# Attention working buffers of the layers block merged into one allocation that the combine stage inherits, with x and s preloaded into it and the combine pipeline rewritten around it

A Trainium2 kernel in raw Bass, reviewed for correctness before it was run.

## The reference

~~~python
import numpy as np
import jax
import jax.numpy as jnp
def _softmax(x, axis=-1):
    return jax.nn.softmax(x, axis=axis)
def _gelu(x):
    return jax.nn.gelu(x, approximate=True)
def _silu(x):
    return jax.nn.silu(x)
def _sigmoid(x):
    return jax.nn.sigmoid(x)
def _layernorm(x, axis=-1, eps=1e-05):
    m = jnp.mean(x, axis=axis, keepdims=True)
    v = jnp.var(x, axis=axis, keepdims=True)
    return (x - m) / jnp.sqrt(v + eps)
def _scatter_add(tgt, idx, src, axis=0):
    return tgt.at[idx].add(src)
def _segment_sum(src, seg, n):
    return jax.ops.segment_sum(src, seg, n)
kernel_name = 'mk_recurrent_d1_jaxref_r4_60df3b'
def setup_inputs(seed: int=0):
    np.random.seed(seed)
    _w = jnp.asarray
    def _L0_attn_setup():
        import jax, jax.numpy as jnp
        import numpy as np
        def _rope_cos_sin(m, d, dtype=jnp.float32):
            i = jnp.arange(d // 2, dtype=dtype)
            theta = jnp.power(jnp.asarray(10000.0, dtype), -2.0 * (i - 1.0) / d)
            pos = jnp.arange(m, dtype=dtype)
            ang = pos[:, None] * theta[None, :]
            return (jnp.cos(ang), jnp.sin(ang))
        def _rotate(t, cos, sin):
            te = t[..., 0::2]
            to = t[..., 1::2]
            re = te * cos + to * sin
            ro = -te * sin + to * cos
            return jnp.stack((re, ro), axis=-1).reshape(t.shape)
        key = jax.random.key(seed)
        k1, k2, k3, k4 = jax.random.split(key, 4)
        b, m, d = (4, 512, 256)
        scale = 1.0 / np.sqrt(d)
        return {'x': jax.random.normal(k1, (b, m, d), dtype=jnp.float32), 'w_q': jax.random.normal(k2, (d, d), dtype=jnp.float32) * scale, 'w_k': jax.random.normal(k3, (d, d), dtype=jnp.float32) * scale, 'w_v': jax.random.normal(k4, (d, d), dtype=jnp.float32) * scale}
    _L0_attn_in = _L0_attn_setup()
    def _L0_ffn_setup():
        import jax, jax.numpy as jnp
        import numpy as np
        DIM = 256
        DEPTH = 2
        HEADS = 8
        DIM_HEAD = 64
        WINDOW = 128
        INNER = HEADS * DIM_HEAD
        HID = int(DIM * 4 * 2 / 3)
        B, N = (2, 2048)
        QK_SCALE = 8.0
        def shift_token(t):
            t1, t2 = jnp.split(t, 2, axis=-1)
            t2 = jnp.pad(t2, ((0, 0), (1, 0), (0, 0)))[:, :-1]
            return jnp.concatenate([t1, t2], axis=-1)
        def l2norm(t):
            return t / jnp.clip(jnp.linalg.norm(t, axis=-1, keepdims=True), 1e-12)
        def rotate_half(x):
            x1, x2 = jnp.split(x, 2, axis=-1)
            return jnp.concatenate([-x2, x1], axis=-1)
        def rotary_xpos(q, k):
            n = q.shape[-2]
            half_idx = jnp.arange(0, DIM_HEAD, 2, dtype=jnp.float32)
            inv_freq = 1.0 / 10000.0 ** (half_idx / DIM_HEAD)
            t = jnp.arange(n, dtype=jnp.float32)
            freqs = t[:, None] * inv_freq[None, :]
            freqs = jnp.concatenate([freqs, freqs], axis=-1)
            base = (half_idx + 0.4 * DIM_HEAD) / (1.4 * DIM_HEAD)
            power = (t - n // 2) / float(WINDOW // 2)
            scale = base[None, :] ** power[:, None]
            scale = jnp.concatenate([scale, scale], axis=-1)
            cos, sin = (jnp.cos(freqs), jnp.sin(freqs))
            q = q * cos * scale + rotate_half(q) * sin * scale
            k = k * cos / scale + rotate_half(k) * sin / scale
            return (q, k)
        def local_attention(q, k, v):
            b, h, n, d = q.shape
            w = n // WINDOW
            bq = q.reshape(b, h, w, WINDOW, d) * QK_SCALE
            bk = k.reshape(b, h, w, WINDOW, d)
            bv = v.reshape(b, h, w, WINDOW, d)
            def look_around(t):
                p = jnp.pad(t, ((0, 0), (0, 0), (1, 0), (0, 0), (0, 0)))
                return jnp.concatenate([p[:, :, :w], p[:, :, 1:]], axis=3)
            bk, bv = (look_around(bk), look_around(bv))
            bt = jnp.arange(n).reshape(w, WINDOW)
            btp = jnp.pad(bt, ((1, 0), (0, 0)), constant_values=-1)
            btk = jnp.concatenate([btp[:w], btp[1:]], axis=1)
            sim = jnp.einsum('bhwid,bhwjd->bhwij', bq, bk)
            i = bt[:, :, None]
            j = btk[:, None, :]
            mask = (i < j) | (i > j + WINDOW) | (j == -1)
            sim = jnp.where(mask, -jnp.finfo(sim.dtype).max, sim)
            attn = jax.nn.softmax(sim, axis=-1)
            out = jnp.einsum('bhwij,bhwjd->bhwid', attn, bv)
            return out.reshape(b, h, n, d)
        def _layer(x, wqkv, qs, ksc, wo, lg, lb, w1, b1, w2, b2):
            b, n, _ = x.shape
            h = shift_token(x)
            qkv = h @ wqkv
            q, k, v = jnp.split(qkv, 3, axis=-1)
            to_heads = lambda t: t.reshape(b, n, HEADS, DIM_HEAD).transpose(0, 2, 1, 3)
            q, k, v = (to_heads(q), to_heads(k), to_heads(v))
            q = l2norm(q) * qs
            k = l2norm(k) * ksc
            q, k = rotary_xpos(q, k)
            o = local_attention(q, k, v)
            o = o.transpose(0, 2, 1, 3).reshape(b, n, INNER)
            x = x + o @ wo
            h = shift_token(x)
            mu = h.mean(-1, keepdims=True)
            var = h.var(-1, keepdims=True)
            h = (h - mu) / jnp.sqrt(var + 1e-05) * lg + lb
            h = h @ w1 + b1
            a, g = jnp.split(h, 2, axis=-1)
            h = a * jax.nn.gelu(g, approximate=False)
            x = x + h @ w2 + b2
            return x
        key = jax.random.key(seed)
        ks = jax.random.split(key, 6)
        return {'x': jax.random.normal(ks[0], (B, N, DIM), jnp.float32), 'wqkv': jax.random.normal(ks[1], (DEPTH, DIM, 3 * INNER), jnp.float32) * 0.02, 'q_scale': jnp.ones((DEPTH, DIM_HEAD), jnp.float32), 'k_scale': jnp.ones((DEPTH, DIM_HEAD), jnp.float32), 'wo': jax.random.normal(ks[2], (DEPTH, INNER, DIM), jnp.float32) * 0.02, 'ln_g': jnp.ones((DEPTH, DIM), jnp.float32), 'ln_b': jnp.zeros((DEPTH, DIM), jnp.float32), 'w1': jax.random.normal(ks[3], (DEPTH, DIM, 2 * HID), jnp.float32) * 0.02, 'b1': jnp.zeros((DEPTH, 2 * HID), jnp.float32), 'w2': jax.random.normal(ks[4], (DEPTH, HID, DIM), jnp.float32) * 0.02, 'b2': jnp.zeros((DEPTH, DIM), jnp.float32)}
    _L0_ffn_in = _L0_ffn_setup()
    _d = {'L0_attn_x': _L0_attn_in['x'], 'L0_attn_w_q': _L0_attn_in['w_q'], 'L0_attn_w_k': _L0_attn_in['w_k'], 'L0_attn_w_v': _L0_attn_in['w_v'], 'L0_ffn_wqkv': _L0_ffn_in['wqkv'], 'L0_ffn_q_scale': _L0_ffn_in['q_scale'], 'L0_ffn_k_scale': _L0_ffn_in['k_scale'], 'L0_ffn_wo': _L0_ffn_in['wo'], 'L0_ffn_ln_g': _L0_ffn_in['ln_g'], 'L0_ffn_ln_b': _L0_ffn_in['ln_b'], 'L0_ffn_w1': _L0_ffn_in['w1'], 'L0_ffn_b1': _L0_ffn_in['b1'], 'L0_ffn_w2': _L0_ffn_in['w2'], 'L0_ffn_b2': _L0_ffn_in['b2']}
    _x0 = _d['L0_attn_x']
    _d['L0_attn_x'] = jax.random.normal(jax.random.fold_in(jax.random.key(seed), 1), (8, 512, 256), dtype=_x0.dtype)
    del _x0
    return _d
def reference(L0_attn_x, L0_attn_w_q, L0_attn_w_k, L0_attn_w_v, L0_ffn_wqkv, L0_ffn_q_scale, L0_ffn_k_scale, L0_ffn_wo, L0_ffn_ln_g, L0_ffn_ln_b, L0_ffn_w1, L0_ffn_b1, L0_ffn_w2, L0_ffn_b2):
    def _L0_attn_ref(x, w_q, w_k, w_v):
        import jax, jax.numpy as jnp
        import numpy as np
        def _rope_cos_sin(m, d, dtype=jnp.float32):
            i = jnp.arange(d // 2, dtype=dtype)
            theta = jnp.power(jnp.asarray(10000.0, dtype), -2.0 * (i - 1.0) / d)
            pos = jnp.arange(m, dtype=dtype)
            ang = pos[:, None] * theta[None, :]
            return (jnp.cos(ang), jnp.sin(ang))
        def _rotate(t, cos, sin):
            te = t[..., 0::2]
            to = t[..., 1::2]
            re = te * cos + to * sin
            ro = -te * sin + to * cos
            return jnp.stack((re, ro), axis=-1).reshape(t.shape)
        b, m, d = x.shape
        q = jnp.einsum('bmd,ed->bme', x, w_q)
        k = jnp.einsum('bmd,ed->bme', x, w_k)
        v = jnp.einsum('bmd,ed->bme', x, w_v)
        cos, sin = _rope_cos_sin(m, d, x.dtype)
        q_rot = _rotate(q, cos, sin)
        k_rot = _rotate(k, cos, sin)
        scores = jnp.einsum('bqd,bkd->bqk', q_rot, k_rot) / jnp.sqrt(jnp.asarray(d, x.dtype))
        causal = jnp.tril(jnp.ones((m, m), dtype=bool))
        scores = jnp.where(causal[None], scores, jnp.asarray(-jnp.inf, scores.dtype))
        attn = jax.nn.softmax(scores, axis=-1)
        return jnp.einsum('bqk,bkd->bqd', attn, v)
    def _L0_ffn_ref(x, wqkv, q_scale, k_scale, wo, ln_g, ln_b, w1, b1, w2, b2):
        import jax, jax.numpy as jnp
        import numpy as np
        DIM = 256
        DEPTH = 2
        HEADS = 8
        DIM_HEAD = 64
        WINDOW = 128
        INNER = HEADS * DIM_HEAD
        HID = int(DIM * 4 * 2 / 3)
        B, N = (2, 2048)
        QK_SCALE = 8.0
        def shift_token(t):
            t1, t2 = jnp.split(t, 2, axis=-1)
            t2 = jnp.pad(t2, ((0, 0), (1, 0), (0, 0)))[:, :-1]
            return jnp.concatenate([t1, t2], axis=-1)
        def l2norm(t):
            return t / jnp.clip(jnp.linalg.norm(t, axis=-1, keepdims=True), 1e-12)
        def rotate_half(x):
            x1, x2 = jnp.split(x, 2, axis=-1)
            return jnp.concatenate([-x2, x1], axis=-1)
        def rotary_xpos(q, k):
            n = q.shape[-2]
            half_idx = jnp.arange(0, DIM_HEAD, 2, dtype=jnp.float32)
            inv_freq = 1.0 / 10000.0 ** (half_idx / DIM_HEAD)
            t = jnp.arange(n, dtype=jnp.float32)
            freqs = t[:, None] * inv_freq[None, :]
            freqs = jnp.concatenate([freqs, freqs], axis=-1)
            base = (half_idx + 0.4 * DIM_HEAD) / (1.4 * DIM_HEAD)
            power = (t - n // 2) / float(WINDOW // 2)
            scale = base[None, :] ** power[:, None]
            scale = jnp.concatenate([scale, scale], axis=-1)
            cos, sin = (jnp.cos(freqs), jnp.sin(freqs))
            q = q * cos * scale + rotate_half(q) * sin * scale
            k = k * cos / scale + rotate_half(k) * sin / scale
            return (q, k)
        def local_attention(q, k, v):
            b, h, n, d = q.shape
            w = n // WINDOW
            bq = q.reshape(b, h, w, WINDOW, d) * QK_SCALE
            bk = k.reshape(b, h, w, WINDOW, d)
            bv = v.reshape(b, h, w, WINDOW, d)
            def look_around(t):
                p = jnp.pad(t, ((0, 0), (0, 0), (1, 0), (0, 0), (0, 0)))
                return jnp.concatenate([p[:, :, :w], p[:, :, 1:]], axis=3)
            bk, bv = (look_around(bk), look_around(bv))
            bt = jnp.arange(n).reshape(w, WINDOW)
            btp = jnp.pad(bt, ((1, 0), (0, 0)), constant_values=-1)
            btk = jnp.concatenate([btp[:w], btp[1:]], axis=1)
            sim = jnp.einsum('bhwid,bhwjd->bhwij', bq, bk)
            i = bt[:, :, None]
            j = btk[:, None, :]
            mask = (i < j) | (i > j + WINDOW) | (j == -1)
            sim = jnp.where(mask, -jnp.finfo(sim.dtype).max, sim)
            attn = jax.nn.softmax(sim, axis=-1)
            out = jnp.einsum('bhwij,bhwjd->bhwid', attn, bv)
            return out.reshape(b, h, n, d)
        def _layer(x, wqkv, qs, ksc, wo, lg, lb, w1, b1, w2, b2):
            b, n, _ = x.shape
            h = shift_token(x)
            qkv = h @ wqkv
            q, k, v = jnp.split(qkv, 3, axis=-1)
            to_heads = lambda t: t.reshape(b, n, HEADS, DIM_HEAD).transpose(0, 2, 1, 3)
            q, k, v = (to_heads(q), to_heads(k), to_heads(v))
            q = l2norm(q) * qs
            k = l2norm(k) * ksc
            q, k = rotary_xpos(q, k)
            o = local_attention(q, k, v)
            o = o.transpose(0, 2, 1, 3).reshape(b, n, INNER)
            x = x + o @ wo
            h = shift_token(x)
            mu = h.mean(-1, keepdims=True)
            var = h.var(-1, keepdims=True)
            h = (h - mu) / jnp.sqrt(var + 1e-05) * lg + lb
            h = h @ w1 + b1
            a, g = jnp.split(h, 2, axis=-1)
            h = a * jax.nn.gelu(g, approximate=False)
            x = x + h @ w2 + b2
            return x
        for l in range(DEPTH):
            x = _layer(x, wqkv[l], q_scale[l], k_scale[l], wo[l], ln_g[l], ln_b[l], w1[l], b1[l], w2[l], b2[l])
        return x
    x = L0_attn_x
    xn = _layernorm(x, axis=-1)
    s = _L0_attn_ref(xn, L0_attn_w_q, L0_attn_w_k, L0_attn_w_v)
    g = _silu(_L0_ffn_ref(xn, L0_ffn_wqkv, L0_ffn_q_scale, L0_ffn_k_scale, L0_ffn_wo, L0_ffn_ln_g, L0_ffn_ln_b, L0_ffn_w1, L0_ffn_b1, L0_ffn_w2, L0_ffn_b2))
    x = x + s * g
    return x
_drawn_inputs = setup_inputs
def setup_inputs(seed=0):
    import zlib
    import numpy as np
    out = dict(_drawn_inputs(seed))
    spreads = {'L0_ffn_q_scale': (1.0, 0.6),
     'L0_ffn_k_scale': (1.0, 0.6),
     'L0_ffn_ln_g': (1.0, 0.6),
     'L0_ffn_ln_b': (0.0, 0.8),
     'L0_ffn_b1': (0.0, 0.8),
     'L0_ffn_b2': (0.0, 2.0)}
    factors = {'L0_ffn_wqkv': 7.236, 'L0_ffn_wo': 7.031, 'L0_ffn_w1': 8.0, 'L0_ffn_w2': 8.0}
    for name, (base, spread) in spreads.items():
        noise = np.random.default_rng([zlib.crc32(name.encode()), seed]).standard_normal(out[name].shape)
        drawn = base * np.exp(spread * noise) if base else spread * noise
        out[name] = jnp.asarray(drawn.astype(out[name].dtype))
    for name, factor in factors.items():
        out[name] = (out[name] * factor).astype(out[name].dtype)
    return out
~~~

## The kernel before

This version passed the check below.

Parts that the change does not touch are left out, as marked.

~~~python
from contextlib import ExitStack
import numpy as np
import concourse.bass as bass
from concourse import mybir
ALU = mybir.AluOpType
ACT = mybir.ActivationFunctionType
AX = mybir.AxisListType
F32 = mybir.dt.float32
F32R = mybir.dt.float32r
BF16 = mybir.dt.bfloat16
P = 128
B, N, D = 8, 512, 256
TT = N // P
KD = D // P
HEADS, DH = 8, 64
INNER = HEADS * DH
HID = int(D * 4 * 2 / 3)
HFULL = HID // P
HREM = HID - HFULL * P
HT = HFULL + 1
W1T = 2 * HFULL + 1
GATE0 = 64
LAYERS = 2
QK_SCALE = 8.0
EPS = 1e-5
XW = 2 * (N + 4)
X1 = N + 4
NLE = "natural_log_exp_and_others"
def ge(engine, sem, value):
    if not isinstance(value, int) or value > 0:
        engine.wait_ge(sem, value)
def at(ap, i):
    return ap[:, bass.ds(i, 1)]
def x_view(xT, b):
    return xT[:, bass.ds(b, 1), 0:2 * X1].rearrange("p b (k c) -> p (b k) c", k=KD)[:, :, 0:N]
def h_view(xT, b):
    return xT[:, bass.ds(b, 1), 0:2 * (X1 - 1)].rearrange("p b (k c) -> p (b k) c", k=KD)[:, :, 0:N]
def spread(ap, n):
# ... lines 39 to 47 left out
class Weights:
    def __init__(self, ctx, nc, io):
        def sb(name, shape, dt=F32):
            return ctx.enter_context(nc.sbuf_tensor("w_" + name, shape, dt))
# ... lines 52 to 67 left out
        self.S = {n: ctx.enter_context(nc.semaphore("w_" + n)) for n in names}
# ... lines 69 to 83 left out
    def load_small(self, sp, scl, scls):
# ... lines 85 to 87 left out
        for l in range(LAYERS):
# ... lines 89 to 96 left out
            for dst, n in ((self.gcol, "ln_g"), (self.bcol, "ln_b"), (self.b2col, "b2")):
                sp.dma_start(dst[:, l, :], io[n][l].rearrange("(k p) -> p k", p=P), allow_slow_non_contiguous=True).then_inc(small, 16)
            b1 = io["b1"][l]
            for s in range(2):
# ... lines 101 to 104 left out
    SMALL = 16 * (1 + LAYERS * (2 + 2 * 3 + 3 + 4))
# ... lines 106 to 115 left out
    def low_w1(self, dve, layer, stage, k):
        dve.wait_ge(self.S["w1_hi"], KD * layer + k + 1)
        dve.scalar_tensor_tensor(out=self.w1_lo[:, k, :], in0=stage[:, k, :], scalar=self.gcol[:, layer, k:k + 1],
                                 in1=self.w1_hi[:, k, :].bitcast(F32), op0=ALU.mult, op1=ALU.subtract).then_inc(self.S["w1_lo"], 1)
    def b1_products(self, pe, layer, stage, ps):
        pe.wait_ge(self.S["w1_in"], 64 * (layer + 1))
        pe.wait_ge(self.S["small"], self.SMALL)
# ... lines 123 to 125 left out
        last.then_inc(self.S["b1_ps"], 1)
    def b1_columns(self, dve, layer, ps):
        dve.wait_ge(self.S["b1_ps"], layer + 1)
        dve.tensor_tensor(self.b1col[:, layer, :], ps[:, 0:W1T], self.b1raw[:, layer, :], ALU.add).then_inc(self.S["b1_sb"], 1)
def attention_block(nc, io, W, xT, ident, identb, epsc):
    ctx = ExitStack()
    with ctx:
        def sb(name, shape, dt=F32):
            return ctx.enter_context(nc.sbuf_tensor(name, shape, dt))
        def pb(name):
            return ctx.enter_context(nc.psum_tensor(name, [P, 512], F32))
        def sem(name):
            return ctx.enter_context(nc.semaphore("a_" + name))
        QKW = 2 * D
# ... lines 140 to 162 left out
        V = sb("a_v", [P, TT, D])
        QK = sb("a_qk", [P, 2 * KD, N])
        Pr = sb("a_p", [P, TT, N])
        PT = sb("a_pt", [P, TT, N])
# ... lines 167 to 170 left out
        O = sb("a_o", [P, TT, D])
# ... lines 172 to 179 left out
        S = {n: sem(n) for n in names}
# ... lines 181 to 185 left out
        TILES = 2 * TT
# ... lines 187 to 191 left out
        WS = W.S
        @block.sync
        def _(sp):
            sp.dma_start(x_in[:, :, :], x_v[0]).then_inc(S["x_in0"], 16)
            for j, w in enumerate(("wq", "wk", "wv")):
                sp.dma_start(wraw[:, KD * j:KD * (j + 1), :], io[w].rearrange("(k p) d -> p k d", p=P)).then_inc(S["w_in"], 16)
# ... lines 198 to 208 left out
            def step(i, front, back):
                if front and not (isinstance(i, int) and i == B - 1):
                    ge(sp, S["xn"], i + 1)
                    sp.dma_start(at(x_in[:, :, :].unsqueeze(1), 0), x_v[bass.ds(i + 1, 1)].rearrange("b p t d -> p b t d")).then_inc(S["x_in0"], 16)
                if back:
                    ge(sp, S["o_sb"], TT * i)
                    sp.dma_start(s_v[bass.ds(i - 1, 1)].rearrange("b p t d -> p b t d"), O[:, :, :].unsqueeze(1)).then_inc(S["out_dma"], 16)
            step(0, True, False)
            with sp.Fori(1, B - 1) as i:
# ... lines 218 to 223 left out
        def _(pool):
            pool.wait_ge(S["c_in"], 48)
            pool.wait_ge(WS["small"], W.SMALL)
            for l in range(LAYERS):
                for tab, s in ((W.cosT, scl), (W.sinT, scls)):
                    rows = tab[:, l].rearrange("p t j d -> p t (j d)")
                    pool.tensor_tensor(rows, rows, s[:, l].rearrange("p j d -> p (j d)").unsqueeze(1).broadcast_to([P, TT, 2 * DH]), ALU.mult).then_inc(WS["tabs"], 1)
            def step(i, front, back):
                if front:
                    for t in range(TT):
# ... lines 234 to 237 left out
                        tab = sinT[:, t, :].rearrange("p (c s) -> p c s", s=2).unsqueeze(1).broadcast_to([P, 2, D // 2, 2])
                        pool.tensor_tensor(dst[:, :, :, 0], src[:, :, :, 1], tab[:, :, :, 0], ALU.mult).then_inc(S["t2_done"], 1)
                        pool.tensor_tensor(dst[:, :, :, 1], src[:, :, :, 0], tab[:, :, :, 1], ALU.mult).then_inc(S["t2_done"], 1)
            pipeline(pool, step)
        @block.scalar
        def _(act):
# ... lines 244 to 249 left out
            def proj(i, t):
                n = TILES * i + t
                ge(act, S["proj_ps"], n + 1)
                if t < TT:
                    ge(act, S["rot_done"], TT * i + t - 1)
                    act.activation(raw[:, t % 2, :], ring[t % 2][:, :], ACT.Copy).then_inc(S["proj_sb"], 1)
                else:
                    act.activation(V[:, t - TT, :], ring[t % 2][:, 0:D], ACT.Copy).then_inc(S["proj_sb"], 1)
# ... lines 258 to 317 left out
        def _(dve):
# ... lines 319 to 324 left out
            def norm(i):
                ge(dve, S["x_in0"], 16 * (i + 1))
                for t in range(TT):
                    dve.bn_stats(stats[:, t, :], x_in[:, t, :]).then_inc(S["bn"], 1)
                ge(dve, S["bn"], TT * (i + 1))
                dve.memset(spare[:, :], 0.0)
# ... lines 331 to 345 left out
            def rotate(i, t):
                ge(dve, S["proj_sb"], TILES * i + t + 1)
                r = rot[:, t, :].rearrange("p (q d) -> p q d", q=2)
                tab = cosT[:, t, :].unsqueeze(1).broadcast_to([P, 2, D])
                dve.tensor_tensor(r, raw[:, t % 2, :].rearrange("p (q d) -> p q d", q=2), tab, ALU.mult).then_inc(S["t1_done"], 1)
                ge(dve, S["t1_done"], TT * i + t + 1)
                ge(dve, S["t2_done"], 2 * (TT * i + t + 1))
                dve.tensor_tensor(rot[:, t, :], rot[:, t, :], t2[:, t % 2, :], ALU.add).then_inc(S["rot_done"], 1)
            def maxima(i, t):
                n = TT * (i - 1) + t + 1
                ge(dve, S["s_ps"], n)
                dve.reduce_max(mx[:, t:t + 1], psS[t % 2][:, 0:(t + 1) * P], AX.X).then_inc(S["m_red"], 1)
                ge(dve, S["m_red"], n)
                dve.tensor_scalar(nb[:, t:t + 1], mx[:, t:t + 1], -scale, None, ALU.mult).then_inc(S["m_bias"], 1)
            def inverse(i, t):
                ge(dve, S["exp_done"], TT * (i - 1) + t + 1)
                dve.reciprocal(rinv[:, t:t + 1], sums[:, t:t + 1]).then_inc(S["rinv_done"], 1)
            def p_copy(i, t):
                w = (t + 1) * P
                ge(dve, S["pT_ps"], TT * (i - 1) + t + 1)
                dve.tensor_copy(PT[:, t, 0:w], psP[t % 2][:, 0:w]).then_inc(S["pT_sb"], 1)
            def step(i, front, back):
                if front:
# ... lines 369 to 407 left out
        def _(pe):
# ... lines 409 to 440 left out
            def qk_transposes(i, t):
                ge(pe, S["rot_done"], TT * i + t + 1)
                ge(pe, S["qkT_sb"], TT * i + t)
                for a in range(2 * KD):
                    last = pe.transpose(psT[:, a * P:(a + 1) * P], rot[:, t, a * P:(a + 1) * P], ident[:, :])
                last.then_inc(S["qkT_ps"], 1)
            def scores(i, t):
                w = (t + 1) * P
                ge(pe, S["qkT_sb"], TT * i)
                if t >= 2:
                    ge(pe, S["exp_done"], TT * (i - 1) + t - 1)
                pe.matmul(psS[t % 2][:, 0:w], identb[:, :], maskT[:, N - w:N], start=True, stop=False)
                for k in range(KD):
                    last = pe.matmul(psS[t % 2][:, 0:w], QK[:, k, t * P:(t + 1) * P], QK[:, KD + k, 0:w], start=False, stop=(k == KD - 1))
                last.then_inc(S["s_ps"], 1)
            def p_transposes(i, t):
# ... lines 457 to 459 left out
                for k in range(t + 1):
                    last = pe.transpose(psP[t % 2][:, k * P:(k + 1) * P], Pr[:, t, k * P:(k + 1) * P], ident[:, :])
                last.then_inc(S["pT_ps"], 1)
            def values(i, t):
# ... lines 464 to 478 left out
                if front:
                    project(i, 0)
                if back:
                    scores(i, 2)
                    p_transposes(i, 1)
                    values(i, 0)
                if front:
                    project(i, 1)
                if back:
                    scores(i, 3)
                    p_transposes(i, 2)
                    values(i, 1)
                if front:
                    project(i, 2)
                if back:
                    p_transposes(i, 3)
                    values(i, 2)
                if front:
                    project(i, 3)
                if back:
                    values(i, 3)
                if not front:
                    W.b1_products(pe, 0, stage1, psT)
                if front:
                    for t in range(TT):
                        qk_transposes(i, t)
                    for t in range(TT, 2 * TT):
                        project(i, t)
            pipeline(pe, step)
def layers_block(nc, io, W, xT, ident, identb, ones, epsc):
    ctx = ExitStack()
    with ctx:
        def sb(name, shape, dt=F32):
            return ctx.enter_context(nc.sbuf_tensor("l_" + name, shape, dt))
        def pb(name, n=1):
            return ctx.enter_context(nc.psum_tensor("l_" + name, [P, 512 * n], F32))
        def sem(name):
            return ctx.enter_context(nc.semaphore("l_" + name))
        QKW = 2 * INNER
        wq_hi, wq_lo, w1_hi, w1_lo, wo, w2 = W.wq_hi, W.wq_lo, W.w1_hi, W.w1_lo, W.wo, W.w2
        b1col, b2col = W.b1col, W.b2col
        cosT, sinT, maskT = W.cosT, W.sinT, W.maskT
        raw = sb("raw", [P, 2, QKW])
        Pr = raw
        tmp = sb("tmp", [P, 2, QKW])
        sq, t2 = tmp[:, 0, :], tmp[:, 1, :]
        OT = tmp[:, :, :].rearrange("p a (b c) -> p (a b) c", c=N)
        rot = sb("rot", [P, TT, QKW])
        PT = rot
        ssq = sb("ssq", [P, TT, 2 * HEADS])
        lnq = sb("lnq", [P, TT, 2 * HEADS])
        rn = sb("rn", [P, TT, 2 * HEADS])
        sc8 = sb("sc8", [P, TT, HEADS])
        nsc8 = sb("nsc8", [P, TT, HEADS])
        hhi = sb("hhi", [P, KD, N], F32R)
        hlo = sb("hlo", [P, KD, N], F32R)
        FW = sb("FW", [P, 6, N])
        stage1 = FW[:, :, :].rearrange("p a b -> p (a b)")[:, 0:KD * W1T * P].rearrange("p (k n) -> p k n", k=KD)
        dF, sqF, G = FW[:, 0:2, :], FW[:, 2:4, :], FW[:, 4:6, :]
        fhi = sb("fhi", [P, KD, N], F32R)
        flo = sb("flo", [P, KD, N], F32R)
        rstdF = sb("rstdF", [P, N])
        U = sb("U", [P, HT, N])
        QT = sb("QT", [P, 2, INNER // P, N])
        stage = QT[:, :, :, :].rearrange("p a b c -> p (a b c)")[:, 0:KD * 3 * INNER].rearrange("p (k n) -> p k n", k=KD)
        KT = sb("KT", [P, INNER // P, N])
        V = sb("V", [P, TT, INNER])
        mx = sb("mx", [P, 2, TT])
        nb = sb("nb", [P, 2, TT])
        sums = sb("sums", [P, 2, TT])
        rinv = sb("rinv", [P, 2, TT])
        ring = [pb("ring0"), pb("ring1")]
        psS = pb("psS", 2)
        psP = pb("psP", 2)
        psF = pb("psF", 2)
        scores_of = (psS, psF)
        down_of = (psP[:, 0:N], psS[:, 0:N])
        hidden_of = ((psF[:, 0:N], psF[:, N:2 * N]), (ring[0][:, :], ring[1][:, :]))
        names = ("h_ready zeroed "
                 "h_hi h_lo proj_ps proj_sb sq_done ssq_done t1_done t2_done rot_done clamped lnq_done rn_done "
                 "k_scaled sc_done qT_ps qT_sb kT_ps kT_sb s_ps m_red m_bias exp_done rinv_done p_done pT_ps "
                 "pT_sb0 pT_sb1 o_ps o_sb wo_ps x_attn mean_ps d_done sqF_done var_ps lnF_done rstdF_done hn_done "
                 "f_hi f_lo w1_ps gelu_done u_done w2_ps x_ffn").split()
        S = {n: sem(n) for n in names}
        start_at_zero(nc, S.values())
        WS = W.S
        block = ctx.enter_context(nc.Block())
        def heads_of(ap, n):
            return ap.rearrange("p (h d) -> p h d", h=n)
        def pipeline(e, step):
            step(0, 0, None)
            with e.Fori(1, B) as i:
                step(i, 0, 0)
            step(B, 1, 0)
            with e.Fori(B + 1, 2 * B) as i:
                step(i, 1, 1)
            step(2 * B, None, 1)
        @block.sync
        def _(sp):
            sp.wait_ge(S["s_ps"], HEADS * B)
            W.load_wqkv(sp, 1, stage)
            sp.wait_ge(S["wo_ps"], B)
            W.load_wo(sp, 1)
            W.load_w1(sp, 1, stage1)
            sp.wait_ge(S["w2_ps"], KD * B)
            W.load_w2(sp, 1)
        @block.gpsimd
        def _(pool):
            def rotate(i, t, l):
                ge(pool, S["proj_sb"], 3 * (TT * i + t) + 2)
                ge(pool, S["rot_done"], TT * i + t)
                for j in range(2):
                    src = raw[:, t % 2, j * INNER:(j + 1) * INNER].rearrange("p (h s d) -> p h s d", h=HEADS, s=2)
                    dst = t2[:, j * INNER:(j + 1) * INNER].rearrange("p (h s d) -> p h s d", h=HEADS, s=2)
                    tab = sinT[:, l, t, j, :].rearrange("p (s d) -> p s d", s=2)
                    for s in range(2):
                        pool.tensor_tensor(dst[:, :, s, :], src[:, :, 1 - s, :],
                                           tab[:, s, :].unsqueeze(1).broadcast_to([P, HEADS, DH // 2]), ALU.mult).then_inc(S["t2_done"], 1)
            def scale_k(i, t):
                n = TT * i + t + 1
                ge(pool, S["rot_done"], n)
                ge(pool, S["rn_done"], n)
                kr = heads_of(rot[:, t, INNER:QKW], HEADS)
                pool.tensor_tensor(kr, kr, along(rn[:, t, HEADS:2 * HEADS], DH), ALU.mult).then_inc(S["k_scaled"], 1)
            def step(i, la, lf):
                attn, ffn = la is not None, lf is not None
                turn = attn and ffn and la != lf
                def normalize():
                    ge(pool, S["rstdF_done"], i)
                    pool.tensor_tensor(dF, dF, rstdF[:, :].unsqueeze(1).broadcast_to([P, KD, N]), ALU.mult).then_inc(S["hn_done"], 1)
                if ffn and la != lf:
                    normalize()
                    pool.wait_ge(S["hn_done"], i)
                if attn and la != lf:
                    ge(pool, WS["wq_lo"], KD * (la + 1))
                    pool.memset(QT[DH:P, 0, :, :], 0.0)
                    pool.memset(QT[0:DH, 1, :, :], 0.0).then_inc(S["zeroed"], 1)
                    pool.wait_ge(S["zeroed"], la + 1)
                if attn:
# ... lines 618 to 628 left out
                if attn:
                    rotate(i, 3, la)
                    scale_k(i, 3)
                    for h in range(HEADS):
                        ge(pool, S["rinv_done"], HEADS * i + h + 1)
                        pr = Pr[:, h % 2, :].rearrange("p (t c) -> p t c", t=TT)
                        pool.tensor_tensor(pr[:, 0, P:2 * P], pr[:, 0, P:2 * P], rinv[:, h % 2, 0:1].broadcast_to([P, P]), ALU.mult)
                        pool.tensor_tensor(pr[:, 1:TT, :], pr[:, 1:TT, :], along(rinv[:, h % 2, 1:TT], 2 * P), ALU.mult).then_inc(S["p_done"], 1)
            pipeline(pool, step)
        @block.scalar
        def _(act):
            act.preload_act_table_set(NLE)
            def copies(i, t):
                for c in range(3):
                    n = 3 * (TT * i + t) + c
                    ge(act, S["proj_ps"], n + 1)
                    if c == 0 and t >= 2:
                        ge(act, S["rot_done"], TT * i + t - 1)
                    dst = raw[:, t % 2, c * INNER:(c + 1) * INNER] if c < 2 else V[:, t, :]
                    act.activation(dst, ring[(t + c) % 2][:, :], ACT.Copy).then_inc(S["proj_sb"], 1)
                    if c == 1:
                        ge(act, S["proj_sb"], n + 1)
                        ge(act, S["ssq_done"], TT * i + t)
                        act.activation(sq, raw[:, t % 2, :], ACT.Square).then_inc(S["sq_done"], 1)
                ge(act, S["clamped"], TT * i + t + 1)
                act.activation(lnq[:, t, :], ssq[:, t, :], ACT.Ln).then_inc(S["lnq_done"], 1)
                ge(act, S["lnq_done"], TT * i + t + 1)
                act.activation(rn[:, t, :], lnq[:, t, :], ACT.Exp, scale=-0.5).then_inc(S["rn_done"], 1)
            def high(b, n):
                ge(act, S["proj_ps"], 3 * TT * (n - 1))
                act.activation(hhi[:, :, :], h_view(xT, b), ACT.Copy).then_inc(S["h_hi"], 1)
            def q_evac(i, t):
                ge(act, S["qT_ps"], TT * i + t + 1)
# ... lines 662 to 676 left out
            def p_evac(i, h):
                ge(act, S["pT_ps"], HEADS * i + h + 1)
                act.activation(PT[:, h % 2, 0:512], psP[:, 0:512], ACT.Copy).then_inc(S["pT_sb0"], 1)
            def softmax(i, h):
                ge(act, S["m_bias"], HEADS * i + h + 1)
# ... lines 682 to 688 left out
            def step(i, la, lf):
# ... lines 690 to 731 left out
                if attn:
                    act.preload_act_table_set(NLE)
                    high((i + 1) % B, i + 2)
                    for h in range(HEADS + 3):
# ... lines 736 to 739 left out
                        if turn and 4 <= h < 4 + KD:
                            act.wait_ge(S["w1_ps"], HT * B)
                            W.high_w1(act, 1, stage1, h - 4)
                        if h >= 3 and h % 2 == 0:
# ... lines 744 to 749 left out
        def _(dve):
            dve.memset(U[:, HFULL, :], 0.0)
            def rotate(i, t, l):
                n = TT * i + t
                ge(dve, S["sq_done"], n + 1)
                dve.tensor_reduce(ssq[:, t, :], sq.rearrange("p (h d) -> p h d", d=DH), AX.X, ALU.add).then_inc(S["ssq_done"], 1)
                ge(dve, S["ssq_done"], n + 1)
                dve.tensor_scalar(ssq[:, t, :], ssq[:, t, :], 1e-24, None, ALU.max).then_inc(S["clamped"], 1)
# ... lines 758 to 763 left out
                ge(dve, S["t2_done"], 4 * (n + 1))
                dve.tensor_tensor(rot[:, t, :], rot[:, t, :], t2, ALU.add).then_inc(S["rot_done"], 1)
            def gated(i, j, l):
                u = i - 1
                ge(dve, S["gelu_done"], HT * u + j + 1)
                gate, value = hidden_of[j % 2]
                if j < HFULL:
                    dve.scalar_tensor_tensor(out=U[:, j, :], in0=value, scalar=b1col[:, l, j:j + 1], in1=G[:, j % 2, :],
                                             op0=ALU.add, op1=ALU.mult).then_inc(S["u_done"], 1)
                else:
                    dve.scalar_tensor_tensor(out=U[0:HREM, j, :], in0=gate[0:HREM, :], scalar=b1col[0:HREM, l, 2 * HFULL:W1T],
                                             in1=G[0:HREM, j % 2, :], op0=ALU.add, op1=ALU.mult).then_inc(S["u_done"], 1)
            def low(b, n):
                ge(dve, S["h_hi"], n)
                dve.tensor_tensor(hlo[:, :, :], h_view(xT, b), hhi[:, :, :].bitcast(F32), ALU.subtract).then_inc(S["h_lo"], 1)
            def add_ffn(i, c, l):
                ge(dve, S["w2_ps"], KD * (i - 1) + c + 1)
                xk = xT[:, bass.ds(i - 1 - B * l, 1), c * X1:c * X1 + N]
                dve.scalar_tensor_tensor(out=xk, in0=down_of[c].unsqueeze(1), scalar=b2col[:, l, c:c + 1], in1=xk,
                                         op0=ALU.add, op1=ALU.add).then_inc(S["x_ffn"], 1)
            def k_evac(i, t):
                ge(dve, S["kT_ps"], TT * i + t + 1)
                dve.tensor_copy(KT[:, :, t * P:(t + 1) * P], psS[:, 512:1024].rearrange("p (a c) -> p a c", c=P)).then_inc(S["kT_sb"], 1)
            def step(i, la, lf):
                attn, ffn = la is not None, lf is not None
# ... lines 789 to 812 left out
                if attn:
                    k_evac(i, 3)
                    ge(dve, S["rn_done"], TT * (i + 1))
                    dve.tensor_scalar(sc8[:, :, :], rn[:, :, 0:HEADS], QK_SCALE, None, ALU.mult)
                    dve.tensor_scalar(nsc8[:, :, :], rn[:, :, 0:HEADS], -QK_SCALE, None, ALU.mult).then_inc(S["sc_done"], 1)
                if ffn:
                    for j in range(1, HT):
# ... lines 820 to 827 left out
                else:
                    ge(dve, S["sc_done"], i + 1)
                    for h in range(HEADS + 2):
                        ps = scores_of[h % 2]
                        if h < HEADS:
                            n = HEADS * i + h + 1
                            ge(dve, S["s_ps"], n)
                            dve.reduce_max(mx[:, h % 2, 0:1], ps[:, P:2 * P], AX.X)
                            dve.reduce_max(mx[:, h % 2, 1:TT], ps[:, 2 * P:].rearrange("p (t c) -> p t c", c=2 * P), AX.X).then_inc(S["m_red"], 1)
                            ge(dve, S["m_red"], n)
                            dve.tensor_tensor(nb[:, h % 2, :], mx[:, h % 2, :], nsc8[:, :, h], ALU.mult).then_inc(S["m_bias"], 1)
                        if h >= 2:
                            ge(dve, S["pT_ps"], HEADS * i + h - 1)
                            dve.tensor_copy(PT[:, h % 2, 512:896], psP[:, 512:896]).then_inc(S["pT_sb1"], 1)
                        if h < HEADS:
                            ge(dve, S["exp_done"], HEADS * i + h + 1)
# ... lines 844 to 850 left out
                if attn:
                    ge(dve, S["wo_ps"], i + 1)
                    for k in range(KD):
                        xk = xT[:, bass.ds(i - B * la, 1), k * X1:k * X1 + N]
                        dve.tensor_tensor(xk, xk, psP[:, k * N:(k + 1) * N].unsqueeze(1), ALU.add).then_inc(S["x_attn"], 1)
                    if turn:
                        W.b1_columns(dve, 1, psF)
                    ge(dve, S["x_attn"], KD * (i + 1))
                    dve.tensor_scalar(dF, h_view(xT, i - B * la), 1.0, None, ALU.mult).then_inc(S["h_ready"], 1)
            low(0, 1)
            pipeline(dve, step)
        @block.tensor
        def _(pe):
# ... lines 864 to 957 left out
            def output(i):
                for a in range(INNER // P):
                    ge(pe, S["o_sb"], HEADS // 2 * i + a + 1)
                    for c in range(KD):
                        last = pe.matmul(psP[:, c * N:(c + 1) * N], wo[:, a, c * P:(c + 1) * P], OT[:, a, :],
                                         start=(a == 0), stop=(a == INNER // P - 1))
                last.then_inc(S["wo_ps"], 1)
            def step(i, la, lf):
                attn, ffn = la is not None, lf is not None
# ... lines 967 to 970 left out
                if turn:
                    pe.wait_ge(WS["wq_lo"], KD * LAYERS)
                if attn:
                    project(i, 0)
# ... lines 975 to 990 left out
                if ffn:
                    for j in range(1, HT):
                        hidden(i, j, attn)
                if attn and la != lf:
# ... lines 995 to 997 left out
                if ffn:
                    ge(pe, S["x_attn"], KD * i)
                    down(i, 0, range(HT))
                if attn:
                    for h in range(1, HEADS + 3):
                        if h < HEADS:
                            scores(i, h)
                        if 2 <= h < HEADS + 2:
                            if ffn and h == HEADS:
                                ge(pe, S["exp_done"], HEADS * i + HEADS - 1)
                                down(i, 1, range(0, 2))
                            if ffn and h == HEADS + 1:
                                down(i, 1, range(2, HT))
                            p_transposes(i, h - 2, ffn)
                        if h >= 3:
                            values(i, h - 3)
                    if turn:
                        pe.wait_ge(WS["wo_in"], 16 * LAYERS)
                    output(i)
                    if turn:
                        ge(pe, S["exp_done"], HEADS * (i + 1))
                        W.b1_products(pe, 1, stage1, psF)
                        pe.wait_ge(WS["w1_lo"], KD * LAYERS)
                        pe.wait_ge(WS["w2_in"], 32 * LAYERS)
                else:
                    down(i, 1, range(HT))
            pe.wait_ge(WS["wq_lo"], KD)
            pe.wait_ge(WS["w1_lo"], KD)
            pe.wait_ge(WS["wo_in"], 16)
            pe.wait_ge(WS["w2_in"], 32)
            pipeline(pe, step)
def combine_block(nc, io, xT, ident):
    ctx = ExitStack()
    with ctx:
        def sb(name, shape, dt=F32):
            return ctx.enter_context(nc.sbuf_tensor("c_" + name, shape, dt))
        x_in = sb("x", [P, 2, TT, D])
        s_in = sb("s", [P, 2, TT, D])
        E = sb("e", [P, 2, TT, D])
        O = sb("o", [P, 2, TT, D])
        yT = sb("yT", [P, 2, KD, N])
        ps = [ctx.enter_context(nc.psum_tensor(f"c_ps{j}", [P, TT, D], F32)) for j in range(2)]
        names = "yT x_in0 x_in1 tr silu prod sum out0 out1".split()
        S = {n: ctx.enter_context(nc.semaphore("c_" + n)) for n in names}
        start_at_zero(nc, S.values())
        block = ctx.enter_context(nc.Block())
        x_v = io["x"].rearrange("b (t p) d -> b p t d", p=P)
        s_v = io["s"].rearrange("b (t p) d -> b p t d", p=P)
        o_v = io["out"].rearrange("b (t p) d -> b p t d", p=P)
        def pairs(e, body):
            for par in range(2):
                body(0, par)
            with e.Fori(1, B // 2) as i:
                for par in range(2):
                    body(i, par)
        @block.sync
        def _(sp):
            def load(i, par):
                b = 2 * i + par
                ge(sp, S["sum"], b - 1)
                for dst, src in ((x_in, x_v), (s_in, s_v)):
                    sp.dma_start(at(dst, par), src[bass.ds(b, 1)].rearrange("b p t d -> p b t d")).then_inc(S[f"x_in{par}"], 16)
            pairs(sp, load)
        @block.gpsimd
        def _(pool):
            def body(i, par):
                b = 2 * i + par
                ge(pool, S["silu"], b + 1)
                ge(pool, S[f"x_in{par}"], 32 * (i + 1))
                pool.tensor_tensor(E[:, par], E[:, par], s_in[:, par], ALU.mult).then_inc(S["prod"], 1)
            pairs(pool, body)
        @block.scalar
        def _(act):
            def store(i, par):
                b = 2 * i + par
                ge(act, S["sum"], b + 1)
                act.dma_start(o_v[bass.ds(b, 1)].rearrange("b p t d -> p b t d"), at(O, par)).then_inc(S[f"out{par}"], 16)
            def silu(i, par):
                b = 2 * i + par
                ge(act, S["tr"], b + 1)
                ge(act, S["sum"], b - 1)
                act.activation(E[:, par], ps[par][:, :, :], ACT.Silu).then_inc(S["silu"], 1)
            for par in range(2):
                silu(0, par)
            with act.Fori(1, B // 2) as i:
                for par in range(2):
                    store(i - 1, par)
                    silu(i, par)
            for par in range(2):
                store(B // 2 - 1, par)
            act.wait_ge(S["out0"], 16 * (B // 2))
            act.wait_ge(S["out1"], 16 * (B // 2))
        @block.vector
        def _(dve):
            def copy(i, par):
                b = 2 * i + par
                ge(dve, S["tr"], b - 1)
                dve.tensor_scalar(yT[:, par], x_view(xT, b), 1.0, None, ALU.mult).then_inc(S["yT"], 1)
            def add_x(i, par):
                b = 2 * i + par
                ge(dve, S["prod"], b + 1)
                ge(dve, S[f"out{par}"], 16 * i)
                dve.tensor_tensor(O[:, par], E[:, par], x_in[:, par], ALU.add).then_inc(S["sum"], 1)
            copy(0, 0)
            copy(0, 1)
            add_x(0, 0)
            add_x(0, 1)
            with dve.Fori(1, B // 2) as i:
                copy(i, 0)
                copy(i, 1)
                add_x(i, 0)
                add_x(i, 1)
        @block.tensor
        def _(pe):
            def body(i, par):
                b = 2 * i + par
                ge(pe, S["yT"], b + 1)
                ge(pe, S["silu"], b - 1)
                for t in range(TT):
                    for k in range(KD):
                        last = pe.transpose(ps[par][:, t, k * P:(k + 1) * P], yT[:, par, k, t * P:(t + 1) * P], ident[:, :])
                last.then_inc(S["tr"], 1)
            pairs(pe, body)
def build(nc, io):
    with ExitStack() as ctx:
        xT = ctx.enter_context(nc.sbuf_tensor("xT", [P, B, XW], F32))
        ident = ctx.enter_context(nc.sbuf_tensor("ident", [P, P], F32))
        identb = ctx.enter_context(nc.sbuf_tensor("identb", [P, P], BF16))
        ones = ctx.enter_context(nc.sbuf_tensor("ones", [P, P], F32))
        epsc = ctx.enter_context(nc.sbuf_tensor("eps", [P, 1], F32))
        id_in = ctx.enter_context(nc.semaphore("id_in"))
        id_bf = ctx.enter_context(nc.semaphore("id_bf"))
        with nc.Block() as block:
            @block.sync
            def _(sp):
                sp.dma_start(ident[:, :], io["ident"]).then_inc(id_in, 16)
                sp.wait_ge(id_in, 16)
            @block.vector
            def _(dve):
                dve.memset(ones[:, :], 1.0 / D)
                dve.memset(epsc[:, :], EPS)
                dve.memset(xT[:, :, X1 - 1], 0.0)
                dve.wait_ge(id_in, 16)
                dve.tensor_copy(identb[:, :], ident[:, :]).then_inc(id_bf, 1)
                dve.wait_ge(id_bf, 1)
        W = Weights(ctx, nc, io)
        attention_block(nc, io, W, xT, ident, identb, epsc)
        layers_block(nc, io, W, xT, ident, identb, ones, epsc)
        combine_block(nc, io, xT, ident)
def shape_constants():
    f = np.float32
    i = np.arange(D // 2, dtype=f)
    theta = np.power(f(10000.0), f(-2.0) * (i - f(1.0)) / f(D)).astype(f)
    pos = np.arange(N, dtype=f)
    ang = pos[:, None] * theta[None, :]
    c, s = np.cos(ang).astype(f), np.sin(ang).astype(f)
    acos = np.repeat(c, 2, axis=1)
    asin = np.stack((s, -s), axis=-1).reshape(N, D)
    half = np.arange(0, DH, 2, dtype=f)
    inv = (f(1.0) / np.power(f(10000.0), half / f(DH))).astype(f)
    fr = pos[:, None] * inv[None, :]
    fr = np.concatenate([fr, fr], axis=-1)
    base = (half + f(0.4 * DH)) / f(1.4 * DH)
    power = (pos - f(N // 2)) / f(P // 2)
    xs = np.power(base[None, :], power[:, None]).astype(f)
    xs = np.concatenate([xs, xs], axis=-1)
    c, s = np.cos(fr).astype(f), np.sin(fr).astype(f)
    sign = np.concatenate([-np.ones(DH // 2, f), np.ones(DH // 2, f)])
    fcos = np.stack([c * xs, c / xs], axis=1)
    fsin = np.stack([s * xs * sign, s / xs * sign], axis=1)
    def rows(a):
        return np.ascontiguousarray(a.reshape(TT, P, *a.shape[1:]).swapaxes(0, 1).astype(f))
    q, k = np.arange(P)[:, None], np.arange(P)[None, :]
    own = np.where(k <= q, f(0), f(-3e38))
    prev = np.where(k >= q, f(0), f(-3e38))
    amask = np.concatenate([np.zeros((P, N - P), f), own], axis=1)
    fmask = np.concatenate([prev, own], axis=1)
    return dict(acos=rows(acos), asin=rows(asin), fcos=rows(fcos), fsin=rows(fsin), amask=amask, fmask=fmask, ident=np.eye(P, dtype=f))
NAMES = dict(x="L0_attn_x", wq="L0_attn_w_q", wk="L0_attn_w_k", wv="L0_attn_w_v", wqkv="L0_ffn_wqkv", q_scale="L0_ffn_q_scale",
             k_scale="L0_ffn_k_scale", wo="L0_ffn_wo", ln_g="L0_ffn_ln_g", ln_b="L0_ffn_ln_b", w1="L0_ffn_w1", b1="L0_ffn_b1",
             w2="L0_ffn_w2", b2="L0_ffn_b2")
def kernel(**inputs):
    import ml_dtypes
    import concourse.bacc as _bacc
    from concourse.bass_utils import run_bass_kernel_spmd as _run
    nc = _bacc.Bacc("TRN2", target_bir_lowering=False, num_devices=1)
    arrays, io = {}, {}
# ... lines 1185 to 1188 left out
    for key, a in arrays.items():
        io[key[3:]] = nc.dram_tensor(key, a.shape, mybir.dt.from_np(a.dtype), kind="ExternalInput").ap()
    io["s"] = nc.dram_tensor("scratch_s", (B, N, D), F32, kind="Internal").ap()
    io["out"] = nc.dram_tensor("out_dram", (B, N, D), F32, kind="ExternalOutput").ap()
    build(nc, io)
    r = _run(nc, [arrays], core_ids=[0])
    return r.results[0]["out_dram"]
~~~

## The change

The layers block now carves its attention buffers out of one `att` tensor and its feed-forward buffers out of one `ffn_buf`. Once the last output projection is done, the attention space is dead, so the sync engine loads all of `x` and `s` there while the last feed-forward step still runs. The combine stage then runs in the same allocations and PSUM banks, adds into `x` in place, stores from there, and skews its vector stream so that each copy is issued ahead of the previous pair's add.

~~~diff
--- before.py
+++ after.py
@@ -505,10 +505,10 @@
                     for t in range(TT, 2 * TT):
                         project(i, t)
             pipeline(pe, step)
 def layers_block(nc, io, W, xT, ident, identb, ones, epsc):
-    ctx = ExitStack()
-    with ctx:
+    ctx, stack = ExitStack(), ExitStack()
+    with ctx, stack:
         def sb(name, shape, dt=F32):
             return ctx.enter_context(nc.sbuf_tensor("l_" + name, shape, dt))
         def pb(name, n=1):
             return ctx.enter_context(nc.psum_tensor("l_" + name, [P, 512 * n], F32))
@@ -517,33 +517,37 @@
         QKW = 2 * INNER
         wq_hi, wq_lo, w1_hi, w1_lo, wo, w2 = W.wq_hi, W.wq_lo, W.w1_hi, W.w1_lo, W.wo, W.w2
         b1col, b2col = W.b1col, W.b2col
         cosT, sinT, maskT = W.cosT, W.sinT, W.maskT
-        raw = sb("raw", [P, 2, QKW])
+        att = sb("att", [P, 2, B * TT * D])
+        def part(half, quarter, quarters=1):
+            return att[:, half, quarter * 2 * QKW:(quarter + quarters) * 2 * QKW]
+        raw = part(0, 0).rearrange("p (a c) -> p a c", a=2)
         Pr = raw
-        tmp = sb("tmp", [P, 2, QKW])
+        tmp = part(0, 1).rearrange("p (a c) -> p a c", a=2)
         sq, t2 = tmp[:, 0, :], tmp[:, 1, :]
         OT = tmp[:, :, :].rearrange("p a (b c) -> p (a b) c", c=N)
-        rot = sb("rot", [P, TT, QKW])
+        rot = part(1, 0, 2).rearrange("p (a c) -> p a c", a=TT)
         PT = rot
         ssq = sb("ssq", [P, TT, 2 * HEADS])
         lnq = sb("lnq", [P, TT, 2 * HEADS])
         rn = sb("rn", [P, TT, 2 * HEADS])
         sc8 = sb("sc8", [P, TT, HEADS])
         nsc8 = sb("nsc8", [P, TT, HEADS])
         hhi = sb("hhi", [P, KD, N], F32R)
         hlo = sb("hlo", [P, KD, N], F32R)
-        FW = sb("FW", [P, 6, N])
+        ffn_buf = sb("ffn", [P, 6 + HT, N])
+        FW = ffn_buf[:, 0:6, :]
         stage1 = FW[:, :, :].rearrange("p a b -> p (a b)")[:, 0:KD * W1T * P].rearrange("p (k n) -> p k n", k=KD)
         dF, sqF, G = FW[:, 0:2, :], FW[:, 2:4, :], FW[:, 4:6, :]
         fhi = sb("fhi", [P, KD, N], F32R)
         flo = sb("flo", [P, KD, N], F32R)
         rstdF = sb("rstdF", [P, N])
-        U = sb("U", [P, HT, N])
-        QT = sb("QT", [P, 2, INNER // P, N])
+        U = ffn_buf[:, 6:6 + HT, :]
+        QT = part(1, 2, 2).rearrange("p (a b c) -> p a b c", a=2, b=INNER // P)
         stage = QT[:, :, :, :].rearrange("p a b c -> p (a b c)")[:, 0:KD * 3 * INNER].rearrange("p (k n) -> p k n", k=KD)
-        KT = sb("KT", [P, INNER // P, N])
-        V = sb("V", [P, TT, INNER])
+        KT = part(0, 2).rearrange("p (b c) -> p b c", b=INNER // P)
+        V = part(0, 3).rearrange("p (t c) -> p t c", t=TT)
         mx = sb("mx", [P, 2, TT])
         nb = sb("nb", [P, 2, TT])
         sums = sb("sums", [P, 2, TT])
         rinv = sb("rinv", [P, 2, TT])
@@ -561,9 +565,11 @@
                  "f_hi f_lo w1_ps gelu_done u_done w2_ps x_ffn").split()
         S = {n: sem(n) for n in names}
         start_at_zero(nc, S.values())
         WS = W.S
-        block = ctx.enter_context(nc.Block())
+        xs = att[:, :, :].rearrange("p j (b t d) -> p j b t d", b=B, t=TT)
+        xs_in = [sem("xs_in0"), sem("xs_in1")]
+        block = stack.enter_context(nc.Block())
         def heads_of(ap, n):
             return ap.rearrange("p (h d) -> p h d", h=n)
         def pipeline(e, step):
             step(0, 0, None)
@@ -581,8 +587,13 @@
             W.load_wo(sp, 1)
             W.load_w1(sp, 1, stage1)
             sp.wait_ge(S["w2_ps"], KD * B)
             W.load_w2(sp, 1)
+            sp.wait_ge(S["wo_ps"], LAYERS * B)
+            for half in range(2):
+                few = slice(half * B // 2, (half + 1) * B // 2)
+                for j, n in enumerate(("x", "s")):
+                    sp.dma_start(xs[:, j, few], io[n][few].rearrange("b (t p) d -> p b t d", p=P)).then_inc(xs_in[half], 16)
         @block.gpsimd
         def _(pool):
             def rotate(i, t, l):
                 ge(pool, S["proj_sb"], 3 * (TT * i + t) + 2)
@@ -1025,25 +1036,22 @@
             pe.wait_ge(WS["w1_lo"], KD)
             pe.wait_ge(WS["wo_in"], 16)
             pe.wait_ge(WS["w2_in"], 32)
             pipeline(pe, step)
-def combine_block(nc, io, xT, ident):
+        stack.close()
+        combine_block(nc, io, xT, ident, xs, xs_in, ffn_buf, (psS, psP))
+def combine_block(nc, io, xT, ident, xs, xs_in, buffers, banks):
     ctx = ExitStack()
     with ctx:
-        def sb(name, shape, dt=F32):
-            return ctx.enter_context(nc.sbuf_tensor("c_" + name, shape, dt))
-        x_in = sb("x", [P, 2, TT, D])
-        s_in = sb("s", [P, 2, TT, D])
-        E = sb("e", [P, 2, TT, D])
-        O = sb("o", [P, 2, TT, D])
-        yT = sb("yT", [P, 2, KD, N])
-        ps = [ctx.enter_context(nc.psum_tensor(f"c_ps{j}", [P, TT, D], F32)) for j in range(2)]
-        names = "yT x_in0 x_in1 tr silu prod sum out0 out1".split()
+        x_in, s_in = xs[:, 0], xs[:, 1]
+        yT = buffers[:, 0:2 * KD, :].rearrange("p (a k) n -> p a k n", a=2)
+        E = buffers[:, 2 * KD:4 * KD, :].rearrange("p a n -> p (a n)").rearrange("p (a t d) -> p a t d", a=2, t=TT)
+        Q = buffers[:, 4 * KD:6 * KD, :].rearrange("p a n -> p (a n)").rearrange("p (a t d) -> p a t d", a=2, t=TT)
+        ps = [bank[:, :].rearrange("p (t d) -> p t d", t=TT) for bank in banks]
+        names = "yT tr silu prod sum out".split()
         S = {n: ctx.enter_context(nc.semaphore("c_" + n)) for n in names}
         start_at_zero(nc, S.values())
         block = ctx.enter_context(nc.Block())
-        x_v = io["x"].rearrange("b (t p) d -> b p t d", p=P)
-        s_v = io["s"].rearrange("b (t p) d -> b p t d", p=P)
         o_v = io["out"].rearrange("b (t p) d -> b p t d", p=P)
         def pairs(e, body):
             for par in range(2):
                 body(0, par)
@@ -1051,43 +1059,32 @@
                 for par in range(2):
                     body(i, par)
         @block.sync
         def _(sp):
-            def load(i, par):
+            def store(i, par):
                 b = 2 * i + par
-                ge(sp, S["sum"], b - 1)
-                for dst, src in ((x_in, x_v), (s_in, s_v)):
-                    sp.dma_start(at(dst, par), src[bass.ds(b, 1)].rearrange("b p t d -> p b t d")).then_inc(S[f"x_in{par}"], 16)
-            pairs(sp, load)
+                ge(sp, S["sum"], b + 1)
+                sp.dma_start(o_v[bass.ds(b, 1)].rearrange("b p t d -> p b t d"), x_in[:, bass.ds(b, 1)]).then_inc(S["out"], 16)
+            pairs(sp, store)
+            sp.wait_ge(S["out"], 16 * B)
         @block.gpsimd
         def _(pool):
+            for half in range(2):
+                pool.wait_ge(xs_in[half], 32)
             def body(i, par):
                 b = 2 * i + par
                 ge(pool, S["silu"], b + 1)
-                ge(pool, S[f"x_in{par}"], 32 * (i + 1))
-                pool.tensor_tensor(E[:, par], E[:, par], s_in[:, par], ALU.mult).then_inc(S["prod"], 1)
+                ge(pool, S["sum"], b - 1)
+                pool.tensor_tensor(Q[:, par].unsqueeze(1), E[:, par].unsqueeze(1), s_in[:, bass.ds(b, 1)], ALU.mult).then_inc(S["prod"], 1)
             pairs(pool, body)
         @block.scalar
         def _(act):
-            def store(i, par):
-                b = 2 * i + par
-                ge(act, S["sum"], b + 1)
-                act.dma_start(o_v[bass.ds(b, 1)].rearrange("b p t d -> p b t d"), at(O, par)).then_inc(S[f"out{par}"], 16)
             def silu(i, par):
                 b = 2 * i + par
                 ge(act, S["tr"], b + 1)
-                ge(act, S["sum"], b - 1)
+                ge(act, S["prod"], b - 1)
                 act.activation(E[:, par], ps[par][:, :, :], ACT.Silu).then_inc(S["silu"], 1)
-            for par in range(2):
-                silu(0, par)
-            with act.Fori(1, B // 2) as i:
-                for par in range(2):
-                    store(i - 1, par)
-                    silu(i, par)
-            for par in range(2):
-                store(B // 2 - 1, par)
-            act.wait_ge(S["out0"], 16 * (B // 2))
-            act.wait_ge(S["out1"], 16 * (B // 2))
+            pairs(act, silu)
         @block.vector
         def _(dve):
             def copy(i, par):
                 b = 2 * i + par
@@ -1095,19 +1092,20 @@
                 dve.tensor_scalar(yT[:, par], x_view(xT, b), 1.0, None, ALU.mult).then_inc(S["yT"], 1)
             def add_x(i, par):
                 b = 2 * i + par
                 ge(dve, S["prod"], b + 1)
-                ge(dve, S[f"out{par}"], 16 * i)
-                dve.tensor_tensor(O[:, par], E[:, par], x_in[:, par], ALU.add).then_inc(S["sum"], 1)
-            copy(0, 0)
-            copy(0, 1)
-            add_x(0, 0)
-            add_x(0, 1)
+                xb = x_in[:, bass.ds(b, 1)]
+                dve.tensor_tensor(xb, Q[:, par].unsqueeze(1), xb, ALU.add).then_inc(S["sum"], 1)
+            for half in range(2):
+                dve.wait_ge(xs_in[half], 32)
+            for par in range(2):
+                copy(0, par)
             with dve.Fori(1, B // 2) as i:
-                copy(i, 0)
-                copy(i, 1)
-                add_x(i, 0)
-                add_x(i, 1)
+                for par in range(2):
+                    copy(i, par)
+                    add_x(i - 1, par)
+            for par in range(2):
+                add_x(B // 2 - 1, par)
         @block.tensor
         def _(pe):
             def body(i, par):
                 b = 2 * i + par
@@ -1142,9 +1140,8 @@
                 dve.wait_ge(id_bf, 1)
         W = Weights(ctx, nc, io)
         attention_block(nc, io, W, xT, ident, identb, epsc)
         layers_block(nc, io, W, xT, ident, identb, ones, epsc)
-        combine_block(nc, io, xT, ident)
 def shape_constants():
     f = np.float32
     i = np.arange(D // 2, dtype=f)
     theta = np.power(f(10000.0), f(-2.0) * (i - f(1.0)) / f(D)).astype(f)
~~~

## The check

The check is the build for the chip, then a run in the instruction-level simulator with its race detector on. The run must end, and the outputs must be finite and agree with the reference within bounds. The ways it can end:

A. it passes
B. a data race: two accesses to the same memory (SBUF, PSUM or DRAM) that nothing orders, a PSUM bank conflict among them
C. a semaphore race: a wait that different increments can meet, or an increment or clear that is not ordered with a wait and can change what the wait sees
D. deadlock or hang: instructions wait on each other for ever, whether the build finds the cycle, the simulator stops, or the run times out
E. NaN or inf turns up in an output or on the way
F. wrong values: finite, but they differ from the reference by more than the check allows
G. a read of memory that was never written or still holds another tile's data, or an access out of bounds
H. the build refuses the kernel: no space, an operand or instruction that the hardware rules do not allow, or a check of the builder such as low-precision accumulation
I. the chip stops the program with an error

## The review, before the run

**Carving.** `att` holds 2 x 8192 floats per partition and a quarter is `2 * QKW` = 2048.
- Half 0 holds `raw`, `tmp`, `KT` and `V`, one quarter each. Half 1 holds `rot` and `QT`, two quarters each.
- Every shape matches its part: 2x1024, 2x1024, 4x512, 4x512, 4x1024, 2x4x512. No two parts overlap.
- HID = 682 gives HT = 6, so `ffn_buf` has 12 rows: `FW` 0-5 and `U` 6-11. `stage1` needs 2816 of 3072 floats.
- Total SBUF is unchanged, and combine allocates none. PSUM stays at eight banks.

**Preload over live buffers.** This is the riskiest ordering. The DMAs follow `sp.wait_ge(S["wo_ps"], LAYERS * B)`, which is 16. `output(i)` increments once per attention step, i = 0..15, so 16 means the last one.
- PE reads `QT`, `KT`, `Pr`, `PT`, `V` and `OT` before that increment, in program order.
- Reads of `raw` by Pool and DVE, and of `sq` and `t2` by DVE, lead through `t2_done` and `rot_done` to PE. Pool's work on `Pr` precedes `p_done`; the `OT` writes precede `o_sb`, on which `output` waits.
- After i = 15 only `step(2 * B, None, 1)` remains. It uses `ffn_buf`, `fhi`, `flo`, `rstdF` and PSUM, none of it in `att`. `high((i + 1) % B, i + 2)` writes only `hhi`.
- The load of `s` from DRAM follows the attention block, as before.

**Preload semaphores.** Each half gets two DMAs of 16, and Pool and DVE both wait for 32, the full sum. The semaphores belong to the outer `ctx`, so they outlive `stack.close()`, and combine's clear covers only its own six.

`xs_in` is created after `start_at_zero(nc, S.values())` and is never cleared. This place deserves the least trust. A leftover value from an attention semaphore would let the waits pass early. Layers takes 47 names first. Attention has 21 visible names, and its hidden declarations leave room for perhaps 35 to 40 in all. Under lowest-first or last-freed reuse, `xs_in` therefore falls on indices never incremented. `id_in` likewise starts without a clear.

**Combine, per buffer.**
- `yT[par]`: PE is the reader. `copy` waits `tr >= b-1`, so the transposes of b-2 are done.
- `ps[par]`: PE waits `silu >= b-1`. `psS` and `psP` are separate bank pairs, so ACT and PE do not meet in a bank.
- `E[par]`: ACT now waits `prod >= b-1`. Pool is its only reader, so this suffices.
- `Q[par]`: Pool waits `sum >= b-1`, so `add_x(b-2)` has read it.
- `x_in[b]`: loaded before the `xs_in` waits, updated in place by DVE, stored after `sum >= b+1`, never reused.
- `out`: eight stores of 16 meet the final `16 * B` = 128.
- `yT`, `E` and `Q` take rows 0-3, 4-7 and 8-11 of `ffn_buf`, after the layers block has closed.

**Deadlock.** DVE issues copies 0 and 1, then copy 2, add 0, copy 3, add 1, and so on, ending with adds 6 and 7. Copy 2 needs `tr >= 1`, which needs only copy 0. Add 0 needs product 0, which needs silu 0. Pool at b = 2 needs `sum >= 1`, and add 0 waits for nothing later than product 0. The chain closes for every pair.

**Shapes and build.** `Q[:, par].unsqueeze(1)`, `s_in[:, bass.ds(b, 1)]` and `xb` are all [P, 1, 4, 256], three free dims. The preload has 1 KiB runs, 2048 rows per DMA, far below the per-engine descriptor limit. The store takes a register offset on both the SBUF and DRAM sides. DVE already uses register-held SBUF offsets, and a DMA source doing so is a new form; nothing shown forbids it.

**Numerics.** `E * s + x` is the same fp32 arithmetic as before, and the add reads the unnormalised input `x`, as the reference does.

A 80%, B 7%, C 3%, D 2%, E 1%, F 1%, G 1%, H 4%, I 1%.

Forecast: A

## The result

The version passed the check.

## Why

No earlier try is shown; the version before passed the same check. The pass agrees with the orderings below, which come from the code.

**Preload into the attention space.** The sync engine loads `x` and `s` over all of `att` after `sp.wait_ge(S["wo_ps"], LAYERS * B)`, which is 16. Each attention step runs `output(i)` once, and `last.then_inc(S["wo_ps"], 1)` is the only increment of it in the shown code. Step 0, `Fori(1, B)`, step B and `Fori(B + 1, 2 * B)` give i = 0 to 15, so 16 is reached only by the last projection. The shown work on `raw`, `rot`, `QT`, `KT`, `V`, `Pr`, `PT` and `OT` feeds that projection. The one remaining step, `step(2 * B, None, 1)`, has `attn` false, and its shown code uses `ffn_buf` and buffers outside `att`. A wait for 15 would have let the loads overwrite buffers that the last attention step still used (not run).

**Carving.** A quarter is `2 * QKW` = 2048 floats. `raw`, `tmp`, `KT` and `V` take one each of half 0; `rot` and `QT` take two each of half 1. Nothing overlaps. In `ffn_buf`, `FW` has rows 0 to 5 and `U` rows 6 to 11. A `U` starting at row 4 would have shared rows with `G` (not run).

**Arrival of the preload.** Each `xs_in[half]` receives 16 from the `x` load and 16 from the `s` load. Pool and DVE wait for 32, the full sum, on both halves before touching either array. The Trainium skill's DMA page says that with two DMAs in flight on one semaphore, a partial count does not show which bytes have landed. A wait for 16 would have been such a case.

**Lifetime.** The block sits on `stack`, while memory and semaphores sit on `ctx`. `stack.close()` therefore ends the layers block, while `att`, `xs_in` and the banks stay allocated for `combine_block`.

**Combine slots.** ACT's wait on `E` was loosened from `sum` to `ge(act, S["prod"], b - 1)`. This is sound because the product now goes to `Q`, so Pool is the only reader of `E`. Had the multiply stayed in place in `E`, ACT could have overwritten it while the add was reading it (not run). `Q` is protected by `ge(pool, S["sum"], b - 1)`, and `yT` by the wait on `tr`. Each batch has its own `x_in` slot, so the in-place add needs no wait on a previous store. Eight stores of 16 meet `sp.wait_ge(S["out"], 16 * B)`.

**Skewed vector order.** DVE issues copies 0 and 1, then copy 2, add 0, copy 3, add 1, and so on. Copy 2 needs the transposes of batch 0, which need only copy 0. Add 0 needs product 0, which needs silu 0. Pool's product 2 needs `sum` at 1, which add 0 supplies without waiting for it. The cycle never closes.

**What the evidence does not settle.** `xs_in` is created after `start_at_zero(nc, S.values())` and is not in `S`. Neither the builder's choice of semaphore numbers nor the body of `start_at_zero` is shown. The pass indicates that no leftover value did damage in this run, but not why. Several attention and layers lines are also left out, among them parts of the softmax and of PE's waits.

## On a chip

The code shows no clear for `xs_in`, and the Trainium skill's DMA page wants a DMA semaphore at 0 at its first use; nothing shown says whether a chip run starts with it there. The `x_in[:, bass.ds(b, 1)]` store is the first DMA in the shown code whose SBUF source has a register-held offset, and no chip run of it is shown.

## The review in hindsight

The forecast was right. The deciding step was counting `wo_ps` to 16 over i = 0 to 15 and then asking, buffer by buffer, whether each use in `att` leads to that last projection and whether `step(2 * B, None, 1)` still touches the space. The walk through copies, products and adds closed the deadlock question in the same way.

It also saw why the weaker `prod` wait on `E` suffices: Pool is its only reader once the product has its own buffer `Q`.

One argument is weaker than it reads. The place it trusted least, the uncleared `xs_in`, was closed with "room for perhaps 35 to 40 in all" and "lowest-first or last-freed reuse". The count of attention names is an estimate over left-out lines, and the allocation rule is an assumption. The 47 layers names are countable, the attention total is not. The result agrees with the conclusion but does not prove that reasoning.

## What to carry to other kernels

When a load is moved ahead into space that an earlier phase used, count the increments of the semaphore it waits on over every loop trip, and check that every reader and writer of each carved piece leads to the last one. When several DMAs in flight share a semaphore, check that the wait is for the full sum of all of them. When a wait is loosened, list the remaining readers and writers of the buffer; splitting an in-place result into a second buffer is what can make the weaker wait enough. Check that a semaphore created after a clearing call is known to start at zero.
